# A change to a kernel

A Trainium2 kernel in raw Bass. Each change is traced through the code before it is run; then its result is given, and at the end why.

## The inputs

From the reference program:

~~~python
kernel_name = 'mk_xattn_ffn_d2_seqx_r8_c37d2c'
~~~

The reference program's inputs, by name, type and shape:

~~~text
x: float32 [2, 512, 128]
ctx_1024: float32 [2, 77, 128]
L0_xattn_ln_q_w: float32 [128]
L0_xattn_ln_q_b: float32 [128]
L0_xattn_ln_k_w: float32 [128]
L0_xattn_ln_k_b: float32 [128]
L0_xattn_ln_v_w: float32 [128]
L0_xattn_ln_v_b: float32 [128]
L0_xattn_Wq: float32 [128, 128]
L0_xattn_bq: float32 [128]
L0_xattn_Wk: float32 [128, 128]
L0_xattn_bk: float32 [128]
L0_xattn_Wv: float32 [128, 128]
L0_xattn_bv: float32 [128]
L0_xattn_Wo: float32 [128, 128]
L0_xattn_bo: float32 [128]
L0_ffn_gate_w: float32 [8, 128]
L0_ffn_gate_b: float32 [8]
L0_ffn_up_w: float32 [8, 408, 128]
L0_ffn_up_b: float32 [8, 408]
L0_ffn_gp_w: float32 [8, 408, 128]
L0_ffn_gp_b: float32 [8, 408]
L0_ffn_down_w: float32 [8, 128, 408]
L0_ffn_down_b: float32 [8, 128]
L1_ffn_wr: float32 [128, 8]
L1_ffn_br: float32 [8]
L1_ffn_w1: float32 [8, 128, 512]
L1_ffn_b1: float32 [8, 512]
L1_ffn_w2: float32 [8, 512, 128]
L1_ffn_b2: float32 [8, 128]
~~~

## The kernel

This version passes the check below. Parts that the changes do not touch are left out, as marked.

~~~python
from contextlib import ExitStack
import concourse.bass as bass
from concourse import mybir
F32 = mybir.dt.float32
BF16 = mybir.dt.bfloat16
I32 = mybir.dt.int32
U32 = mybir.dt.uint32
ALU = mybir.AluOpType
ACT = mybir.ActivationFunctionType
AX = mybir.AxisListType
P = 128
D = 128
B = 2
C = 8
CB = C // B
N = C * P
M = 77
H = 16
DH = D // H
HH = H // 2
W = HH * M
J = -(-W // P)
WP = J * P
OW = DH + 1
G = C * 2
E = 8
F0 = 408
K0 = 4
FB0 = F0 // K0
F1 = 512
K1 = 4
T0 = 2 * N // P + E - 1
T1 = N // P + E - 1
ALWAYS = (20, 12)
BI0 = 2 * F0 + D
BI1 = F1 + D
BIAS = E * (BI0 + BI1)
BC = BIAS // P
EPS = 1e-5
NEG = -3.0e38
CONST_PARTS = [("ident", P), ("headmask", H), ("blockmask", J * HH), ("sel", WP), ("before", P),
               ("ones", P), ("iota", P), ("rev", C * E), ("kstep", E * E), ("earlier", E * E),
               ("tstep", T0), ("tilecol", T0 * E), ("tokval", 2 * C * 3)]
FIRST_CONSTS = 4
RING = 6
WARM_TURN = 4
WARM_START = 14
WARM_KEYS = 0
WARM_SCORES = 0
WARM_TAIL = (2, 1)
WARM_RANK = 16
WARM_TABLE = 12
WARM_BETWEEN = 70
CONST_AT = {}
_at = 0
for _name, _n in CONST_PARTS:
    CONST_AT[_name] = (_at, _at + _n)
    _at += _n
CONSTS = _at
CONST_SPLIT = CONST_AT[CONST_PARTS[FIRST_CONSTS][0]][0]
VECS = ["lnqw", "lnqb", "lnkw", "lnkb", "lnvw", "lnvb", "bq", "bk", "bv"]
ROWS = D + 2 * E
def two_blocks(nc, x_in, ctx_in, wqkvo_in, vecs_in, rows_in, consts_in, gate_in, wgu_in,
               dw_in, w1_in, w2_in, bias_in, out):
    stack = ExitStack()
    with stack:
        def sb(name, shape, dt=F32):
            return stack.enter_context(nc.sbuf_tensor(name, shape, dt))
        def bank(name, columns=512):
            return stack.enter_context(nc.psum_tensor(name, [P, columns], F32))
        def sem(name):
            return stack.enter_context(nc.semaphore(name))
        rows0 = nc.dram_tensor("rows0", (N, D), F32).ap()
        back0 = nc.dram_tensor("back0", (2 * N, D), F32).ap()
        rows1 = nc.dram_tensor("rows1", (N, 2 * D), F32).ap()
        parts = nc.dram_tensor("parts", (3, BIAS), BF16).ap()
        x = sb("x", [P, C, D])
        ctx = sb("ctx", [M, B, D])
        wqkvo = sb("wqkvo", [P, 4, D])
        vecs = sb("vecs", [P, len(VECS)])
        rows = sb("rows", [P, ROWS])
        consts = sb("consts", [P, CONSTS])
        gate = sb("gate", [P, 2, E])
        wgu = sb("wgu", [P, E * 2 * F0])
        dw = sb("dw", [FB0, E * K0 * D])
        w1 = sb("w1", [P, E * F1])
        w2 = sb("w2", [P, E * K1 * D])
        bias = sb("bias", [P, BC])
        part = sb("part", [P, 3, BC], BF16)
        rest = sb("rest", [P, 2, BC])
        bias3 = sb("bias3", [3, BIAS], BF16)
        ones3 = sb("ones3", [3, P], BF16)
        stat = sb("stat", [P, C, 6])
        mv = sb("mv", [P, C, 2])
        rstd = sb("rstd", [P, C])
        cstat = sb("cstat", [M, B, 6])
        cmv = sb("cmv", [M, B, 2])
        crstd = sb("crstd", [M, B])
        xn = sb("xn", [P, C, D])
        cn = sb("cn", [M, B, D])
        xbo = sb("xbo", [P, C, D])
        xnT = sb("xnT", [P, N])
        cT = sb("cT", [P, B, M])
        ckT = sb("ckT", [P, B, M])
        cvT = sb("cvT", [P, B, M])
        qT = sb("qT", [P, N])
        kT = sb("kT", [P, B, M])
        v = sb("v", [M, B, D])
        kblk = sb("kblk", [P, B, H, M])
        vblk = sb("vblk", [P, B, 2, J, HH, OW])
        smax = sb("smax", [P, 2, HH])
        prob = sb("prob", [P, 3, WP])
        probT = sb("probT", [P, 2, WP])
        rsum = sb("rsum", [P, H])
        on = sb("on", [P, 2, D])
        onT = sb("onT", [P, 2, D])
        x1 = sb("x1", [P, C, D])
        stat1 = sb("stat1", [P, C, 6])
        mv1 = sb("mv1", [P, C, 2])
        rstd1 = sb("rstd1", [P, C])
        neghalf = sb("neghalf", [P, C])
        idle = sb("idle", [P, 1])
        idle_ones = sb("idle_ones", [P, P], BF16)
        xf = sb("xf", [P, C, D])
        xfT = sb("xfT", [P, 2, D])
        lg = sb("lg", [P, C, E])
        lg2 = sb("lg2", [P, C, E])
        key = sb("key", [P, C, E])
        top = sb("top", [P, 2, C])
        kmax = sb("kmax", [P, 2, C])
        pick = sb("pick", [P, 2, C, E], BF16)
        both = sb("both", [P, C, E], BF16)
        ex = sb("ex", [P, C, E])
        ex2 = sb("ex2", [P, C])
        wt = sb("wt", [P, 5, C])
        weight = sb("weight", [P, 2, C])
        ntl = sb("ntl", [P, E])
        over = sb("over", [P, E, E])
        base = sb("base", [P, E])
        ends = sb("ends", [P, E])
        place = sb("place", [P, C, E])
        slots = sb("slots", [P, 2, C, E])
        slot = sb("slot", [P, 2 * C], I32)
        lane = sb("lane", [P, 2 * C], I32)
        lanef = sb("lanef", [P, 2 * C])
        tilef = sb("tilef", [P, 2 * C])
        intile = sb("intile", [P, 2 * C, T0], BF16)
        tabv = prob[:, :, :].rearrange("p i w -> p (i w)")[:, 0:3 * C * T0].bitcast(BF16).rearrange(
            "p (q k t) -> p q k t", q=2 * C, k=3)
        counts = sb("counts", [P, 3 * P], BF16)
        onehot = probT[:, :, :].rearrange("p i w -> p (i w)")[:, 0:C * P].bitcast(BF16).rearrange(
            "p (q s) -> p q s", q=2 * C)
        slottok = sb("slottok", [P, T0])
        etile = sb("etile", [P, T0, E])
        esum = sb("esum", [P, T0])
        padrow = sb("padrow", [P, T0])
        expert = [sb(f"expert{l}", [P, t], I32) for l, t in enumerate((T0, T1))]
        token = [sb(f"token{l}", [P, t], U32) for l, t in enumerate((T0, T1))]
        used = [sb(f"used{l}", [P, 1], I32) for l in range(2)]
        dest = [sb(f"dest{l}", [P, t], U32) for l, t in enumerate((T0, T1))]
        xs = [sb(f"xs{i}", [P, 2 * D]) for i in range(RING)]
        xsT = [sb(f"xsT{i}", [P, P]) for i in range(2)]
        z = [sb(f"z{i}", [P, F0]) for i in range(2)]
        h = [sb(f"h{i}", [P, F1]) for i in range(2)]
        hT = [sb(f"hT{i}", [P, K1 * P]) for i in range(2)]
        keep = [sb(f"keep{i}", [P, D]) for i in range(4)]
        y = [sb(f"y{i}", [P, D]) for i in range(4)]
        x2n = xn
        x2T = xnT[:, :].rearrange("p (c t) -> p c t", c=C)
        x3T = qT[:, :].rearrange("p (c t) -> p c t", c=C)
        ybk = kblk[:, :, :, :].rearrange("p b h m -> p (b h m)")[:, 0:C * 2 * D].rearrange(
            "p (c j d) -> p c j d", c=C, j=2)
        x2 = wgu[:, 0:N].rearrange("p (c d) -> p c d", c=C)
        row1 = wgu[:, N:3 * N].rearrange("p (c j d) -> p c j d", c=C, j=2)
        prob2T = wgu[0:M, 3 * N:4 * N].rearrange("p (c t) -> p c t", c=C)
        prob2 = wgu[:, 4 * N:4 * N + C * M].rearrange("p (c m) -> p c m", c=C)
        stat2 = sb("stat2", [P, C, 6])
        mv2 = sb("mv2", [P, C, 2])
        rstd2 = sb("rstd2", [P, C])
        smax2 = sb("smax2", [P, C])
        ssum2 = sb("ssum2", [P, C])
        rsum2 = sb("rsum2", [P, C])
        stat3 = sb("stat3", [P, C, 6])
        mv3 = sb("mv3", [P, C, 2])
        rstd3 = sb("rstd3", [P, C])
        psS = [bank("psS0", 1024), bank("psS1", 1024)]
        psT = bank("psT", 1024)
        psO = bank("psO")
        psX = bank("psX")
        b0, b1, b2, b3 = psS[0][:, 0:512], psS[0][:, 512:1024], psS[1][:, 0:512], psS[1][:, 512:1024]
        b4, b5 = psT[:, 0:512], psT[:, 512:1024]
        mis_onT, mis_out, mis_xT = psX[:, 0:128], psX[:, 128:256], psX[:, 256:384]
        logit = psX[:, 384:448].rearrange("p (c e) -> p c e", e=E)
        def wait_past(eng, semaphore, count):
            if count > 0:
                eng.wait_ge(semaphore, count)
        def tiles_used(eng, l):
            eng.wait_ge(experts_ready[l], 1)
            return eng.value_load(used[l][0:1, 0:1], min_val=0, max_val=(T0, T1)[l])
        def cst(name, partitions=P):
            a, b = CONST_AT[name]
            return consts[0:partitions, a:b]
        def vec(name):
            i = VECS.index(name)
            return vecs[:, i:i + 1]
        ident = cst("ident")
        wq, wk, wv, wo = (wqkvo[:, i, :] for i in range(4))
        bo_row, gateb_row, br_row = rows[:, 0:D], rows[:, D:D + E], rows[:, D + E:D + 2 * E]
        x_in_s = [sem(f"x_loaded{b}") for b in range(B)]
        small_s = sem("attention_weights_loaded")
        rows_s = sem("row_vectors_loaded")
        ctx_s = sem("ctx_loaded")
        const_s = sem("first_consts_loaded")
        const2_s = sem("other_consts_loaded")
        counts_ready = sem("counts_ready")
        bias_s = sem("bias_loaded")
        parts_ready = sem("bias_parts_ready")
        parts_stored = sem("bias_parts_stored")
        bias3_s = sem("bias3_loaded")
        f0_w = sem("mixture0_weights_loaded")
        f1_w = sem("mixture1_weights_loaded")
        pool_step = sem("pool_step")
        var_ready = sem("variances_ready")
        rstd_ready = sem("rstd_ready")
        dve_step = sem("dve_step")
        xn_ready = sem("xn_ready")
        cn_ready = sem("cn_ready")
        ctxT_ps = sem("ctxT_in_psum")
        ctxT_ready = sem("ctxT_ready")
        xT_ps = sem("xT_in_psum")
        xnT_ready = sem("xnT_ready")
        idle_ones_ready = sem("idle_ones_ready")
        table_taken = sem("function_table_taken")
        k_ps = sem("k_in_psum")
        kT_ready = sem("kT_ready")
        v_ps = sem("v_in_psum")
        v_ready = sem("v_ready")
        vv_ps = sem("v_spread_in_psum")
        vblk_ready = sem("vblk_ready")
        q_ps = sem("q_in_psum")
        q_ready = sem("q_ready")
        kblk_ready = [sem(f"kblk_ready{b}") for b in range(B)]
        ones_column = sem("ones_columns_ready")
        xbo_ready = sem("xbo_ready")
        prob_zero = sem("prob_padding_zero")
        s_ps = sem("scores_in_psum")
        sub_ready = sem("scores_less_max_ready")
        exp_ready = sem("exp_ready")
# ... lines 249 to 304 left out
            def load_x(b):
                sp.dma_start(x[:, CB * b:CB * (b + 1), :],
                             x_in[b].rearrange("(c p) d -> p c d", p=P)).then_inc(x_in_s[b], 16)
# ... lines 308 to 331 left out
            def all_scattered(l):
                used_here = tiles_used(sp, l)
                with sp.If(used_here > ALWAYS[l]):
                    for i in range(4):
                        sp.wait_ge(scattered[l][i], 16 * len(range(i, (T0, T1)[l], 4)))
                with sp.Else():
                    for i in range(4):
                        sp.wait_ge(scattered[l][i], 16 * len(range(i, ALWAYS[l], 4)))
# ... lines 340 to 356 left out
            def root(r):
                if roots[0] == 0:
                    pool.wait_ge(pool_step, 1)
                roots[0] += 1
                pool.wait_ge(var_ready, roots[0])
                pool.tensor_tensor(r, r, neghalf[0:r.shape[0], 0:r.shape[1]], ALU.pow).then_inc(rstd_ready, 1)
# ... lines 363 to 394 left out
            def gather(l, t):
                source, width = ((rows0, D), (rows1, 2 * D))[l]
                pool.indirect_dma_start(xs[t % RING][:, 0:width], None, source,
                                        bass.IndirectOffsetOnAxis(ap=token[l][:, t:t + 1], axis=0)
                                        ).then_inc(gathered[l][t % RING], 16)
            def scatter(l, t):
                target = (back0, out)[l]
                pool.indirect_dma_start(target, bass.IndirectOffsetOnAxis(ap=dest[l][:, t:t + 1], axis=0),
                                        y[t % 4][:, :], None, bounds_check=target.shape[0] - 1,
                                        oob_is_err=False).then_inc(scattered[l][t % 4], 16)
# ... lines 405 to 436 left out
        def _(dve):
            steps = [0]
            def link(ins):
                steps[0] += 1
                ins.then_inc(dve_step, 1)
                dve.wait_ge(dve_step, steps[0])
# ... lines 443 to 456 left out
            def normal(target, source, m, r, c):
                n = source.shape[0]
                return dve.tensor_scalar(target, source[:, c, :], m[0:n, c, 0:1], r[0:n, c:c + 1],
                                         ALU.subtract, ALU.mult)
            def query_stats(b):
                dve.wait_ge(x_in_s[b], 16)
                stats(x[:, :, :], stat, mv, rstd, range(CB * b, CB * (b + 1)), extra=EPS)
            def query_rows(b):
                dve.wait_ge(rstd_ready, 2 + b)
                for c in range(CB * b, CB * (b + 1)):
                    normal(xn[:, c, :], x[:, :, :], mv, rstd, c).then_inc(xn_ready, 1)
            def queries(b, source):
                dve.wait_ge(q_ps, b + 1)
                dve.tensor_scalar(qT[:, 512 * b:512 * (b + 1)], source, vec("bq"), DH ** -0.5,
                                  ALU.add, ALU.mult).then_inc(q_ready, 1)
# ... lines 472 to 496 left out
            def values_as_rows():
                dve.tensor_copy(cT[:, :, :], raw[:, 1])
                dve.wait_ge(v_ps, 1)
                dve.tensor_copy(v[:, :, :], psO[0:M, 0:B * D].rearrange("p (b d) -> p b d", b=B)
                                ).then_inc(v_ready, 1)
            def values(b):
                mask = cst("blockmask").rearrange("p (j h) -> p j h", j=J).unsqueeze(3).broadcast_to([P, J, HH, DH])
                vv = psT[:, 0:J * D].rearrange("p (j s h c) -> p s j h c", j=J, s=2, h=HH)
                dve.wait_ge(vv_ps, b + 1)
                if b == 0:
                    dve.wait_ge(ones_column, 2 * B)
                for half in range(2):
                    last = dve.tensor_tensor(vblk[:, b, half, :, :, 0:DH], vv[:, half], mask, ALU.mult)
                last.then_inc(vblk_ready, 1)
            def scores(g):
                s = psS[g % 2][:, 0:W].rearrange("p (h m) -> p h m", h=HH)
                dve.wait_ge(s_ps, g + 1)
                link(dve.tensor_reduce(smax[:, g % 2, :], s, AX.X, ALU.max))
                if g == 0:
                    dve.wait_ge(prob_zero, 1)
                if g >= 3:
                    dve.wait_ge(pT_ps, g - 2)
                dve.tensor_tensor(prob[:, g % 3, 0:W].rearrange("p (h m) -> p h m", h=HH), s,
                                  smax[:, g % 2, :].unsqueeze(2).broadcast_to([P, HH, M]), ALU.subtract
                                  ).then_inc(sub_ready, 1)
            def heads(c):
                o = psO[:, 0:H * OW].rearrange("p (h w) -> p h w", h=H)
                dve.wait_ge(o_ps, 2 * c + 2)
                link(dve.reciprocal(rsum[:, :], o[:, :, DH]))
                if c >= 2:
                    dve.wait_ge(onT_ps, c - 1)
                dve.tensor_tensor(on[:, c % 2, :].rearrange("p (h w) -> p h w", h=H), o[:, :, 0:DH],
                                  rsum[:, :].unsqueeze(2).broadcast_to([P, H, DH]), ALU.mult
                                  ).then_inc(on_ready, 1)
            def residual(c):
                dve.wait_ge(out_ps, c + 1)
                if c % CB == 0:
                    dve.wait_ge(xbo_ready, c // CB + 1)
                dve.tensor_tensor(x1[:, c, :], mis_out, xbo[:, c, :], ALU.add).then_inc(x1_ready, 1)
                dve.wait_ge(x1_ready, c + 1)
                stats(x1[:, :, :], stat1, mv1, rstd1, range(c, c + 1))
            def rows_for_gate(c):
                dve.wait_ge(rstd_ready, 3 + c + 1)
                normal(xf[:, c, :], x1[:, :, :], mv1, rstd1, c).then_inc(xf_ready, 1)
# ... lines 541 to 560 left out
            def spread(chunked, *shape):
                return chunked.broadcast_to(list(shape))
# ... lines 563 to 644 left out
            def choice_weights():
                dve.wait_ge(ex_ready, 2)
                link(dve.tensor_reduce(wt[:, 0, :], ex[:, :, :], AX.X, ALU.add))
                link(dve.reciprocal(wt[:, 1, :], wt[:, 0, :]))
                link(dve.tensor_tensor(wt[:, 2, :], ex2[:, :], wt[:, 1, :], ALU.mult))
                link(dve.scalar_tensor_tensor(out=wt[:, 3, :], in0=wt[:, 1, :], scalar=1e-20, in1=wt[:, 2, :],
                                              op0=ALU.add, op1=ALU.add))
                link(dve.reciprocal(wt[:, 4, :], wt[:, 3, :]))
                for j in range(2):
                    last = dve.tensor_tensor(weight[:, j, :], wt[:, 1 + j, :], wt[:, 4, :], ALU.mult)
                link(last)
            route(0)
            choice_weights()
            def mix(l):
                tiles = (T0, T1)[l]
                rows_ = (FB0, P)[l]
                def step(n, tiles):
                    if l == 0 and n < tiles:
                        dve.wait_ge(up_ps[0], n + 1)
                        dve.wait_ge(z_up, n + 1)
                        dve.tensor_tensor(z[n % 2][:, :], (b1, b3)[n % 2][:, 0:F0], z[n % 2][:, :], ALU.mult
                                          ).then_inc(z_ready, 1)
                    if 1 <= n <= tiles:
# ... lines 668 to 692 left out
            def combine(b):
                dve.wait_ge(back_s[b], 16)
                for j, before in enumerate((x1, x2)):
                    for c in groups[b]:
                        last = dve.scalar_tensor_tensor(out=x2[:, c, :], in0=ybk[:, c, j, :],
                                                        scalar=weight[:, j, c:c + 1], in1=before[:, c, :],
                                                        op0=ALU.mult, op1=ALU.add)
                    link(last)
            def attending_stats(b):
                first_root[b] = stats(x2[:, :, :], stat2, mv2, rstd2, groups[b])
            def attending_rows(b):
                dve.wait_ge(rstd_ready, first_root[b])
                for c in groups[b]:
                    last = normal(x2n[:, c, :], x2[:, :, :], mv2, rstd2, c)
                last.then_inc(x2n_ready, 1)
            def less_max(b):
                s2 = (b2, b3)[b][:, 0:CB * M].rearrange("p (c m) -> p c m", m=M)
                dve.wait_ge(s2_ps, b + 1)
                link(dve.tensor_reduce(smax2[:, spans[b]], s2, AX.X, ALU.max))
                dve.tensor_tensor(prob2[:, spans[b], :], s2, smax2[:, spans[b]].unsqueeze(2).broadcast_to([P, CB, M]),
                                  ALU.subtract).then_inc(sub2_ready, 1)
            def row_sums(b):
                dve.wait_ge(exp2_ready, b + 1)
                link(dve.tensor_reduce(ssum2[:, spans[b]], prob2[:, spans[b], :], AX.X, ALU.add))
                link(dve.reciprocal(rsum2[:, spans[b]], ssum2[:, spans[b]]))
            def residual2(b):
                dve.wait_ge(o2_ps, b + 1)
                o2 = (psO, b3)[b][:, :].rearrange("p (c d) -> p c d", c=CB)
                for i, c in enumerate(groups[b]):
                    last = dve.scalar_tensor_tensor(out=row1[:, c, 1, :], in0=o2[:, i, :], scalar=rsum2[:, c:c + 1],
                                                    in1=x2[:, c, :], op0=ALU.mult, op1=ALU.add)
                link(last)
                second_root[b] = stats(row1[:, :, 1, :], stat3, mv3, rstd3, groups[b])
            def mixed_rows(b):
                dve.wait_ge(rstd_ready, second_root[b])
                for c in groups[b]:
                    last = normal(row1[:, c, 0, :], row1[:, :, 1, :], mv3, rstd3, c)
                last.then_inc(row1_ready, 1)
# ... lines 731 to 737 left out
            less_max(0)
            row_sums(0)
            less_max(1)
            residual2(0)
            row_sums(1)
            mixed_rows(0)
            residual2(1)
            mixed_rows(1)
            route(1)
            mix(1)
        @block.scalar
        def _(act):
            def gate_rows(c):
                act.wait_ge(xfT_ps, c + 1)
                if c >= 2:
                    act.wait_ge(logit_ps, c - 1)
                act.copy(xfT[:, c % 2, :], mis_xT).then_inc(xfT_ready, 1)
            def query_rows(b, source):
                act.wait_ge(xT_ps, b + 1)
                act.activation(xnT[:, 512 * b:512 * (b + 1)], source, ACT.Identity, bias=vec("lnqb"),
                               scale=vec("lnqw")).then_inc(xnT_ready, 1)
            def take_table(func):
                act.activation(idle[:, :], neghalf[:, 0:1], func).then_inc(table_taken, 1)
            act.wait_ge(pool_step, 1)
            take_table(ACT.Exp)
            act.wait_ge(small_s, 32)
            query_rows(0, b0)
            for g in range(G + 8):
                if g == 3:
                    query_rows(1, psX[:, :])
                if 2 <= g < G + 2:
                    act.wait_ge(pT_ps, g - 1)
                    if g >= 4:
                        act.wait_ge(o_ps, g - 3)
                    act.copy(probT[:, g % 2, :], psT[:, 0:WP]).then_inc(pT_ready, 1)
                if g < G:
                    act.wait_ge(sub_ready, g + 1)
                    act.activation(prob[:, g % 3, 0:W], prob[:, g % 3, 0:W], ACT.Exp).then_inc(exp_ready, 1)
                if g >= 5 and g % 2 == 1 and (g - 5) // 2 < C:
                    c = (g - 5) // 2
                    act.wait_ge(onT_ps, c + 1)
                    if c >= 2:
                        act.wait_ge(xfT_ps, c - 1)
                    if c >= 2:
                        act.wait_ge(out_ps, c - 1)
                    act.activation(onT[:, c % 2, :], mis_onT, ACT.Identity, bias=vec("bv")).then_inc(onT_ready, 1)
                if g >= 9 and g % 2 == 1 and (g - 9) // 2 < C:
                    gate_rows((g - 9) // 2)
            act.wait_ge(l_less[0], 1)
            act.activation(ex[:, :, :], lg2[:, :, :], ACT.Exp).then_inc(ex_ready, 1)
            act.wait_ge(l_less[0], 2)
            act.activation(ex2[:, :], top[:, 1, :], ACT.Exp).then_inc(ex_ready, 1)
            act.wait_ge(table_taken, 1)
            take_table(ACT.Silu)
            def mix(l):
                tiles = (T0, T1)[l]
                def take(n):
                    act.wait_ge(xsT_ps[l], n + 1)
                    wait_past(act, up_ps[l], n - 1)
                    act.copy(xsT[n % 2][:, :], psX[:, 0:P]).then_inc(xsT_ready[l], 1)
                    if l == 1:
                        wait_past(act, y_ready[1], n - 3)
                        act.copy(keep[n % 4][:, :], xs[n % RING][:, D:2 * D]).then_inc(kept, 1)
                def step(n, tiles):
                    if n + 1 < tiles:
                        take(n + 1)
                    if n < tiles:
                        wait_past(act, hT_ps[l], n - 1)
                        if l == 0:
                            act.wait_ge(up_half, n + 1)
                            act.copy(z[n % 2][:, :], (b0, b2)[n % 2][:, 0:F0]).then_inc(z_up, 1)
                            act.wait_ge(z_ready, n + 1)
                            act.activation(h[n % 2][:, 0:F0], z[n % 2][:, :], ACT.Silu).then_inc(h_ready[0], 1)
                        else:
                            act.wait_ge(up_ps[1], n + 1)
                            act.activation(h[n % 2][:, :], (b0, b1)[n % 2], ACT.Gelu).then_inc(h_ready[1], 1)
                used_here = tiles_used(act, l)
                take(0)
                for n in range(ALWAYS[l]):
                    step(n, tiles)
                with act.If(used_here > ALWAYS[l]):
                    for n in range(ALWAYS[l], tiles + 2):
                        step(n, tiles)
            mix(0)
            act.wait_ge(table_taken, 2)
            take_table(ACT.Exp)
            def attending_rows(b):
                act.wait_ge(x2T_ps, b + 1)
                act.copy(x2T[:, CB * b:CB * (b + 1), :].rearrange("p c t -> p (c t)"), (b0, b1)[b]
                         ).then_inc(x2T_ready, 1)
            def exponentials(b):
                act.wait_ge(sub2_ready, b + 1)
                p2 = prob2[:, CB * b:CB * (b + 1), :].rearrange("p c m -> p (c m)")
                act.activation(p2, p2, ACT.Exp, scale=float(D) ** -0.5).then_inc(exp2_ready, 1)
            def probabilities(b):
                act.wait_ge(p2T_ps, b + 1)
                act.copy(prob2T[:, CB * b:CB * (b + 1), :].rearrange("m c t -> m (c t)"), (b4, b5)[b][0:M, :]
                         ).then_inc(p2T_ready, 1)
            def gate_rows2(b):
                act.wait_ge(x3T_ps, b + 1)
                act.copy(x3T[:, CB * b:CB * (b + 1), :].rearrange("p c t -> p (c t)"), (b0, b1)[b]
                         ).then_inc(x3T_ready, 1)
            attending_rows(0)
            attending_rows(1)
            exponentials(0)
            probabilities(0)
            exponentials(1)
            probabilities(1)
            act.wait_ge(table_taken, 3)
            take_table(ACT.Gelu)
            gate_rows2(0)
            gate_rows2(1)
            mix(1)
        @block.tensor
        def _(pe):
            def keep_warm(n, bank=b4):
                for i in range(n):
                    pe.matmul(bank[:, :].rearrange("p (k t) -> p k t", k=4), idle_ones[:, :],
                              idle_ones[:, :].unsqueeze(1).broadcast_to([P, 4, P]), start=True, stop=True)
            def query_rows(b, target):
                pe.wait_ge(xn_ready, CB * (b + 1))
                for c in range(CB):
                    last = pe.transpose(target[:, P * c:P * (c + 1)], xn[:, CB * b + c, :], ident)
                last.then_inc(xT_ps, 1)
            def queries(b, target):
                pe.wait_ge(xnT_ready, b + 1)
                pe.matmul(target, wq, xnT[:, 512 * b:512 * (b + 1)], start=True, stop=True).then_inc(q_ps, 1)
            pe.wait_ge(idle_ones_ready, 1)
            keep_warm(WARM_START)
            pe.wait_ge(const_s, 16)
            pe.wait_ge(cn_ready, B)
            for source, k in ((cn, 0), (ctx, 1)):
                for b in range(B):
                    i = k * B + b
                    last = pe.transpose(b5[:, i * M:(i + 1) * M], source[:, b, :], ident[0:M, 0:M])
                last.then_inc(ctxT_ps, 1)
            query_rows(0, b0)
            pe.wait_ge(small_s, 32)
            keep_warm(WARM_KEYS)
            pe.wait_ge(ctxT_ready, 1)
            pe.matmul(psX[:, 0:B * M], wk, ckT[:, :, :].rearrange("p b m -> p (b m)"), start=True, stop=True
                      ).then_inc(k_ps, 1)
            queries(0, b2)
            def values(b):
                pe.wait_ge(v_ready, 1)
                if b:
                    pe.wait_ge(vblk_ready, b)
                for j in range(J):
                    last = pe.matmul(psT[:, P * j:P * (j + 1)], cst("sel", M)[:, P * j:P * (j + 1)], v[:, b, :],
                                     start=True, stop=True)
                last.then_inc(vv_ps, 1)
            def scores(g):
                c, s = g // 2, g % 2
                b = c // CB
                if g in (0, G // 2):
                    pe.wait_ge(q_ready, b + 1)
                    pe.wait_ge(kblk_ready[b], 1)
                if g == 1:
                    pe.wait_ge(kblk_ready[0], 2)
                if g >= 2:
                    pe.wait_ge(sub_ready, g - 1)
                keys = kblk[:, b, HH * s:HH * (s + 1), :].rearrange("p h m -> p (h m)")
                pe.matmul(psS[g % 2][:, 0:512], qT[:, P * c:P * (c + 1)], keys[:, 0:512], start=True, stop=True)
                pe.matmul(psS[g % 2][:, 512:W], qT[:, P * c:P * (c + 1)], keys[:, 512:W], start=True, stop=True
                          ).then_inc(s_ps, 1)
            def turn(g):
                pe.wait_ge(exp_ready, g + 1)
                if g >= 1:
                    pe.wait_ge(pT_ready, g)
                else:
                    pe.wait_ge(vblk_ready, B)
                for j in range(J):
                    last = pe.transpose(psT[:, P * j:P * (j + 1)], prob[:, g % 3, P * j:P * (j + 1)], ident)
                last.then_inc(pT_ps, 1)
            def attend(g):
                c, s = g // 2, g % 2
                pe.wait_ge(pT_ready, g + 1)
                if s == 0 and c >= 1:
                    pe.wait_ge(on_ready, c)
                for j in range(J):
                    ha, hb = P * j // M, min((P * (j + 1) - 1) // M, HH - 1) + 1
                    a = OW * (HH * s + ha)
                    last = pe.matmul(psO[:, a:a + OW * (hb - ha)], probT[:, g % 2, P * j:P * (j + 1)],
                                     vblk[:, c // CB, s, j, ha:hb, :].rearrange("p h w -> p (h w)"),
                                     start=(j == 0), stop=(j == J - 1), skip_group_check=True)
                last.then_inc(o_ps, 1)
            keep_warm(WARM_SCORES, b3)
            for g in range(G + 9):
                if g < G:
                    scores(g)
                elif g < G + 4:
                    keep_warm(WARM_TAIL[0], b0)
                else:
                    keep_warm(WARM_TAIL[1], b0)
                if g == 0:
                    pe.wait_ge(ctxT_ready, 2)
                    for i in range(B):
                        last = pe.matmul(psO[0:M, i * D:(i + 1) * D], cvT[:, i, :], wv, start=True, stop=True)
                    last.then_inc(v_ps, 1)
                if g == 1:
                    values(0)
                    values(1)
                if 2 <= g < G + 2:
                    turn(g - 2)
                if 3 <= g < G + 3:
                    attend(g - 3)
                if g == 3:
                    query_rows(1, psX[:, :])
                if g == 3:
                    queries(1, psX[:, :])
                c = (g - 5) // 2
                if g >= 5 and g % 2 == 1 and c < C:
                    pe.wait_ge(on_ready, c + 1)
                    pe.wait_ge(q_ready, B)
                    if c >= 1:
                        pe.wait_ge(x1_ready, c)
                    pe.transpose(mis_onT, on[:, c % 2, :], ident).then_inc(onT_ps, 1)
                c = (g - 9) // 2
                if g >= 9 and g % 2 == 1 and c < C:
                    pe.wait_ge(xf_ready, c + 1)
                    pe.wait_ge(x1_ready, min(c + 2, C))
                    pe.transpose(mis_xT, xf[:, c, :], ident).then_inc(xfT_ps, 1)
                c = (g - 10) // 2
                if g >= 10 and g % 2 == 0 and c < C:
                    pe.wait_ge(xfT_ready, c + 1)
                    if c + 2 < C:
                        pe.wait_ge(onT_ready, c + 3)
                    pe.matmul(logit[:, c, :], xfT[:, c % 2, :], gate[:, 0, :], start=True, stop=True
                              ).then_inc(logit_ps, 1)
                c = (g - 6) // 2
                if g >= 6 and g % 2 == 0 and c < C:
                    pe.wait_ge(onT_ready, c + 1)
                    pe.matmul(mis_out, onT[:, c % 2, :], wo, start=True, stop=True).then_inc(out_ps, 1)
            def route(l):
                chosen = both[:, :, :] if l == 0 else pick[:, 0, :, :]
                before, ones = counts[:, 0:P], counts[:, P:2 * P]
                pe.wait_ge(counts_ready, 1)
                pe.wait_ge(pick_ready[l], 1)
                pe.matmul(b0[:, 0:C * E], before, chosen.rearrange("p c e -> p (c e)"), start=True, stop=False,
                          skip_group_check=True)
                for s in range(1, C):
                    pe.matmul(b0[:, s * E:C * E], ones, chosen[:, 0:C - s, :].rearrange("p c e -> p (c e)"),
                              start=False, stop=(s == C - 1), skip_group_check=True)
                for c in range(C):
                    last = pe.matmul(b1[:, 0:E], ones, chosen[:, c, :], start=(c == 0), stop=(c == C - 1))
                last.then_inc(rank_ps[l], 1)
                keep_warm(WARM_RANK)
                pe.wait_ge(spread_ready[l], 1)
                q, tiles = ((2 * C, T0), (C, T1))[l]
                for i in range(q):
                    pe.wait_ge(onehot_ready[l], i + 1)
                    last = pe.matmul(b5[:, 0:3 * tiles].rearrange("p (k t) -> p k t", k=3), onehot[:, i, :],
                                     tabv[:, i, :, 0:tiles], start=(i == 0), stop=(i == q - 1))
                last.then_inc(table_ps[l], 1)
                pe.wait_ge(experts_ready[l], 1)
                keep_warm(WARM_TABLE)
            def mix(l):
                tiles = (T0, T1)[l]
                its = {}
                def choose(n):
                    its[n] = pe.value_load(expert[l][0:1, n:n + 1], min_val=0, max_val=E - 1)
                def take(n):
                    pe.wait_ge(gathered[l][n % RING], (n // RING + 1) * 16)
                    wait_past(pe, xsT_ready[l], n)
                    pe.transpose(psX[:, 0:P], xs[n % RING][:, 0:D], ident
                                 ).then_inc(xsT_ps[l], 1)
                def up(n):
                    e = its[n]
                    pe.wait_ge(xsT_ready[l], n + 1)
                    wait_past(pe, (z_ready, h_ready[1])[l], n - 1)
                    if l == 0:
                        for k, target in enumerate(((b0, b1), (b2, b3))[n % 2]):
                            pe.matmul(target[:, 0:F0], xsT[n % 2][:, :], wgu[:, bass.ds(e * (2 * F0) + (1 - k) * F0, F0)],
                                      start=True, stop=False)
                            last = pe.matmul(target[:, 0:F0], ones3[:, :], bias3[:, bass.ds(e * BI0 + (1 - k) * F0, F0)],
                                             start=False, stop=True)
                            if k == 0:
                                last.then_inc(up_half, 1)
                    else:
                        target = (b0, b1)[n % 2]
                        pe.matmul(target, xsT[n % 2][:, :], w1[:, bass.ds(e * F1, F1)], start=True, stop=False)
                        last = pe.matmul(target, ones3[:, :], bias3[:, bass.ds(e * BI1 + E * BI0, F1)],
                                         start=False, stop=True)
                    last.then_inc(up_ps[l], 1)
                def turn(n):
                    pe.wait_ge(h_ready[l], n + 1)
                    wait_past(pe, hT_ready[l], n)
                    f = (FB0, P)[l]
                    for k in range(K0):
                        last = pe.transpose(b4[0:f, P * k:P * (k + 1)], h[n % 2][:, f * k:f * (k + 1)], ident)
                    last.then_inc(hT_ps[l], 1)
                def down(n):
                    e = its[n]
                    pe.wait_ge(hT_ready[l], n + 1)
                    wait_past(pe, y_ready[l], n)
                    f = (FB0, P)[l]
                    target = psO[:, 0:D]
                    w, stride, b_at = ((dw, K0 * D, e * BI0 + 2 * F0), (w2, K1 * D, e * BI1 + (E * BI0 + F1)))[l]
                    for k in range(K0):
                        pe.matmul(target, hT[n % 2][0:f, P * k:P * (k + 1)], w[:, bass.ds(e * stride + k * D, D)],
                                  start=(k == 0), stop=False)
                    pe.matmul(target, ones3[:, :], bias3[:, bass.ds(b_at, D)], start=False, stop=True
                              ).then_inc(y_ps[l], 1)
                def step(n, tiles):
                    if n + 1 < tiles:
                        take(n + 1)
                    if n < tiles:
                        up(n)
                    if 1 <= n <= tiles:
                        turn(n - 1)
                    if n + 1 < tiles:
                        choose(n + 1)
                    if 2 <= n <= tiles + 1:
                        down(n - 2)
                pe.wait_ge((f0_w, f1_w)[l], (48, 32)[l])
                used_here = tiles_used(pe, l)
                choose(0)
                take(0)
                for n in range(ALWAYS[l]):
                    step(n, tiles)
                with pe.If(used_here > ALWAYS[l]):
                    for n in range(ALWAYS[l], tiles + 2):
                        step(n, tiles)
                with pe.Else():
                    for n in range(ALWAYS[l], ALWAYS[l] + 2):
                        step(n, ALWAYS[l])
                    for n in range(ALWAYS[l] + 1, tiles):
                        pe.wait_ge(gathered[l][n % RING], (n // RING + 1) * 16)
            route(0)
            pe.wait_ge(bias3_s, 16)
            pe.wait_ge(pool_step, 4)
            mix(0)
            keep_warm(WARM_BETWEEN)
            for b in range(B):
                pe.wait_ge(x2n_ready, b + 1)
                for c in range(CB):
                    last = pe.transpose((b0, b1)[b][:, P * c:P * (c + 1)], x2n[:, CB * b + c, :], ident)
                last.then_inc(x2T_ps, 1)
                keep_warm(WARM_TURN)
                pe.wait_ge(x2T_ready, b + 1)
                for c in range(CB):
                    last = pe.matmul((b2, b3)[b][:, M * c:M * (c + 1)], x2T[:, CB * b + c, :], cT[:, b, :],
                                     start=True, stop=True)
                last.then_inc(s2_ps, 1)
                keep_warm(WARM_TURN)
            for b in range(B):
                pe.wait_ge(exp2_ready, b + 1)
                for c in range(CB):
                    last = pe.transpose((b4, b5)[b][0:M, P * c:P * (c + 1)], prob2[:, CB * b + c, :], ident)
                last.then_inc(p2T_ps, 1)
                pe.wait_ge(p2T_ready, b + 1)
                for c in range(CB):
                    last = pe.matmul((psO, b3)[b][:, D * c:D * (c + 1)], prob2T[:, CB * b + c, :], ctx[:, b, :],
                                     start=True, stop=True)
                last.then_inc(o2_ps, 1)
            for b in range(B):
                pe.wait_ge(row1_ready, b + 1)
                for c in range(CB):
                    last = pe.transpose((b0, b1)[b][:, P * c:P * (c + 1)], row1[:, CB * b + c, 0, :], ident)
                last.then_inc(x3T_ps, 1)
                keep_warm(WARM_TURN)
                pe.wait_ge(x3T_ready, b + 1)
                for c in range(CB * b, CB * (b + 1)):
                    pe.matmul(logit[:, c, :], x3T[:, c, :], gate[:, 1, :], start=True, stop=True
                              ).then_inc(logit1_ps, 1)
            route(1)
            mix(1)
def constant_table():
    import numpy as np
    p = np.arange(P)[:, None]
    parts = {}
    parts["ident"] = np.eye(P)
    parts["headmask"] = p // DH == np.arange(H)[None, :]
    j, hh = np.arange(J)[:, None], np.arange(HH)[None, :]
    flat = P * j[None] + p[:, :, None]
    parts["blockmask"] = flat // M == hh[None]
    sel = np.zeros((P, WP))
    sel[np.arange(W) % M, np.arange(W)] = 1
    parts["sel"] = sel
    parts["before"] = p < np.arange(P)[None, :]
    parts["ones"] = np.ones((P, P))
    e = np.arange(E)
    one = np.ones((P, 1))
    parts["rev"] = one * np.tile(E - e, C)[None]
    parts["kstep"] = one * np.tile(P * e, E)[None]
    parts["earlier"] = one * (e[None, :] < e[:, None]).reshape(1, -1)
    parts["iota"] = one * np.arange(P)[None]
    parts["tstep"] = one * (P * np.arange(T0))[None]
    parts["tilecol"] = one * np.repeat(np.arange(T0), E)[None]
    q = np.arange(2 * C)[None, :]
    parts["tokval"] = np.stack([P * (q % C) + 0 * p, q // C + 1 + 0 * p, p + 0 * q], 2)
    return np.concatenate([parts[name].reshape(P, n) for name, n in CONST_PARTS], 1).astype(np.float32)
def kernel(**inputs):
    import numpy as np
    import concourse.bacc as bacc
    from concourse.bass_utils import run_bass_kernel_spmd
    a = {k: np.asarray(val) for k, val in inputs.items()}
    f0, f1, x0 = "L0_ffn_", "L1_ffn_", "L0_xattn_"
    arrays = {
        "x": a["x"],
        "ctx": a["ctx_1024"],
        "wqkvo": np.stack([a[x0 + w] for w in ("Wq", "Wk", "Wv", "Wo")], 1),
# ... lines 1140 to 1153 left out
    aps = [nc.dram_tensor(k, val.shape, mybir.dt.from_np(val.dtype), kind="ExternalInput").ap()
           for k, val in arrays.items()]
    out = nc.dram_tensor("out", (N, D), F32, kind="ExternalOutput").ap()
# ... lines 1157 to 1160 left out
~~~

## The check

Each version is built for the chip and then run in the instruction-level simulator with its race detector on. The run must end, and the outputs must be finite and agree with the reference within bounds. A version can fail by a data race, a semaphore race, a deadlock, NaN or inf, wrong values, a read of memory that it has not written, or a refusal by the build. The simulator fills memory that was never written with NaN and refuses most reads of bytes that still belong to an earlier tile. The race detector takes semaphore waits and drains, with what follows from them, as order. Queue order serves between TensorE's matmuls and transposes, except in the row-tile case below; on another engine it does not order a compute instruction's write after an earlier compute instruction's read, whatever the distance. It also counts as data races, when nothing orders them, two engines on one PSUM bank and 32-partition quadrant, reads included; two matmuls from different row tiles of one tiling mode into one bank and quadrant; and two Pool instructions in which different Q7 cores both read or both write the same 16 partitions, the cores being counted from each operand's start partition. A wait on an engine's compute instruction covers its earlier compute instructions. Most reads of SBUF or PSUM bytes last written under another tensor's name are refused, padding included.

## Change 1, to the kernel above

~~~diff
--- before.py
+++ after.py
@@ -43,9 +43,10 @@
                ("tstep", T0), ("tilecol", T0 * E), ("tokval", 2 * C * 3)]
 FIRST_CONSTS = 4
 RING = 6
+WARM_VALUES = 3
 WARM_TURN = 4
 WARM_START = 14
-WARM_KEYS = 0
+WARM_KEYS = 2
 WARM_SCORES = 0
 WARM_TAIL = (2, 1)
 WARM_RANK = 16
@@ -935,7 +936,9 @@
                         last = pe.matmul(psO[0:M, i * D:(i + 1) * D], cvT[:, i, :], wv, start=True, stop=True)
                     last.then_inc(v_ps, 1)
                 if g == 1:
+                    keep_warm(WARM_VALUES, b3)
                     values(0)
+                    keep_warm(WARM_VALUES, b3)
                     values(1)
                 if 2 <= g < G + 2:
                     turn(g - 2)
~~~

### Trace

1. The diff, hunk by hunk.
 - Constants: a new `WARM_VALUES = 3`, and `WARM_KEYS` goes from 0 to 2. The existing call `keep_warm(WARM_KEYS)` now issues two matmuls into its default bank `b4`, which is `psT[:, 0:512]`.
 - PE loop, `g == 1`: `keep_warm(WARM_VALUES, b3)` is added before `values(0)` and again before `values(1)`. Bank `b3` is `psS[1][:, 512:1024]`. No semaphore, wait, shape or tensor is added.

2. Operands of the added matmuls. The output `bank[:, :].rearrange("p (k t) -> p k t", k=4)` is 4 x 128 = 512 fp32 = 2 KiB, one bank. The moving operand is `idle_ones` broadcast to [P, 4, P], the stationary one is `idle_ones` [P, P] bf16. Both are legal for TensorE. `pe.wait_ge(idle_ones_ready, 1)` comes before every use, so the bytes are covered just as for the `WARM_START` matmuls.

3. `WARM_KEYS` = 2: does anyone hold `b4` at that point? The PE stream is: 14 warm matmuls into `b4`, transposes of `cn` and `ctx` into `b5[:, i * M:(i + 1) * M]` (columns 0 to 307 of the other half of `psT`), `query_rows(0, b0)`, `pe.wait_ge(small_s, 32)`, then the two new ones into `b4`. The DVE evacuation that follows `ctxT_ps` concerns `b5`, a different 2 KiB bank. The first useful data in `b4` comes from `values(0)`, `psT[:, P * j:P * (j + 1)]` with `start=True`, later on the same TensorE queue. The Trainium skill (PSUM page) says matmuls start and complete in program order, so PSUM writes land in issue order. This place closes.

4. Who uses `b3` around `g == 1`? W = HH * M = 8 * 77 = 616 and J = 5. In `scores(g)` for g = 1, PE runs `pe.matmul(psS[g % 2][:, 0:512], ...)` into `b2`, then `pe.matmul(psS[g % 2][:, 512:W], ...)` into columns 512 to 615 of `psS[1]`. Those are columns 0 to 103 of `b3`. The second matmul carries `.then_inc(s_ps, 1)`, bringing `s_ps` to 2.

5. The reader is DVE `scores(1)`: `s = psS[g % 2][:, 0:W]`, `dve.wait_ge(s_ps, g + 1)` with value 2, then `tensor_reduce(smax[:, 1, :], s, ...)`, and after it the subtraction into `prob[:, 1, 0:W]`, which reads `s` again and raises `sub_ready` to 2. Both reads cover `b3` columns 0 to 103 on all 128 partitions.

6. Question: does PE wait for that reader before the added matmuls? Trip g = 0: `scores(0)` into `psS[0]`, then the v matmuls into `psO`. Trip g = 1: `scores(1)` first waits for `kblk_ready[0]` >= 2 and writes `psS[1]`, then straight into `keep_warm(WARM_VALUES, b3)`. The wait that guards `psS[1]` against overwriting is `pe.wait_ge(sub_ready, g - 1)` in `scores(g)`. At g = 3 it asks for 2, two trips later. At g = 1 `if g >= 2` is false, so not even `sub_ready` 1 is asked. Between the `s_ps` increment to 2 and the first warm matmul there is no wait at all.

7. Could an earlier wait give the order? Anything PE waited on before `scores(1)` precedes the increment to `s_ps` = 2, and DVE reads only after that increment. No earlier wait can therefore cover this read. The three warm matmuls write all 512 columns of `b3` on 128 partitions while the DVE read is free to run. That is a write against a read of the same bytes, and also two engines on one bank and quadrant. The skill's PSUM page reports `PSUM_COLLISION` for such a pair.

8. The second call, after `values(0)`: `values(0)` waits `v_ready` >= 1 only, set by the DVE copy of `v`. `values(1)` waits `vblk_ready` >= 1, after the second warm group. Neither names `sub_ready`, and whatever the DVE call order is (its lines are left out), the first group is unordered already.

9. Values: the warm product is a sum of `idle_ones` over 128 partitions with `start=True`, overwriting the scores of head 6's tail and head 7 for chunk 0, second half. If the writes land before DVE's reads, those scores are lost and the outputs are finite but wrong. That outcome depends on timing; the missing order does not.

10. Other uses of the name: `keep_warm(WARM_SCORES, b3)` stands before the loop with count 0 and before `scores(1)`, so it adds nothing. The tail calls into `b0` are unchanged.

11. Weighing. The `WARM_KEYS` change is closed by the separate bank. The first `b3` warm group races with DVE's reads of `psS[1][:, 512:616]` on every schedule, since nothing orders them. Wrong values would be a consequence and rank below. The forecast is a data race on PSUM.

Verdict before the run: it fails with a data race (chance of passing: 2 in 100).

### Result

The version failed with a data race.

~~~text
PsumBankConflict: PSUM bank conflict (core 0): DVE READ(psS1) and the earlier PE WRITE(psS1) both use PSUM bank 3, partitions 0-31, and nothing orders them: the earlier instruction is PE instruction #43 and engine DVE is only synchronized with PE instructions through #32.
Prior Instruction I-1964 :  PE Matmult out=[dt.float32@psS1_set+512:[[1024, 128], [1, 512]]] in=[dt.bfloat16@idle_ones_set:[[128, 128], [0, 4], [1, 128]], dt.bfloat16@idle_ones_set:[[128, 128], [1, 128]]] start_tensor_calc=True stop_tensor_calc=True tile_size=(128, 128) tile_position=(0, 0) 
Current Instruction I-600 : DVE TensorReduce wait:S[scores_in_psum]>=2 out=[dt.float32@smax_set+8:[[16, 128], [1, 8]]] in=[dt.float32@psS1_set:[[1024, 128], [77, 8], [1, 77]]] op=AluOpType.max axis=AxisListType.X  update:S[dve_step]++1
~~~

## Trying a fix

Steps 6 and 7 found it: bank 3 is `b3`, #32 the increment of `s_ps` to 2, I-600 DVE's waiting reduce. Counting puts #33 to #35 before `values(0)` and #41 to #43 after it: both groups race, and each needs a bank with no pending reader.

~~~diff
--- before.py
+++ after.py
@@ -937,7 +937,7 @@
                     last.then_inc(v_ps, 1)
                 if g == 1:
-                    keep_warm(WARM_VALUES, b3)
+                    keep_warm(WARM_VALUES)
                     values(0)
-                    keep_warm(WARM_VALUES, b3)
+                    keep_warm(WARM_VALUES, psO[:, :])
                     values(1)
                 if 2 <= g < G + 2:
~~~

Before `values(0)`, `b4` holds only warm products, and `values(0)` overwrites it in queue order. After it, `psO` is free: its wait on `v_ready` covers DVE's copy of `v`, and `attend(0)` later restarts that bank with `start=(j == 0)`. No wait is added, so no deadlock arises. The remaining risk is a left-out reader of `b4` or `psO`, which looks unlikely. Chance of passing: 93 in 100.

The patched version passed the check.

The pass confirms that both groups, in `b4` before `values(0)` and `psO` after it, meet no unordered reader. Every added matmul stays and no wait is added, so the patch cures the fault and gives up only the choice of `b3`. The two moves were not tested apart, the message named only the second group, and that no left-out line has an unordered access to `b4` or `psO` there was a guess, which the pass bears out. The patched version was not run on a chip.

## Why change 1 failed

The deciding rule is the check's: a PE write and a DVE read of one PSUM bank and quadrant need an order between them. Before the change, PE's next write to `psS[1]` after `scores(1)` was `scores(3)`, whose `pe.wait_ge(sub_ready, g - 1)` follows DVE's reads.

By the Trainium skill's PSUM page a run on a chip goes wrong if the two overlap: `PSUM_COLLISION`, status 1004, bad reads. A warm write that lands first also replaces the scores. Not run on a chip.

The trace in hindsight. The forecast was right; steps 6 and 7 decided it. Step 6 dwells on the first group, while the message names a write of the second, which step 8 leaves open with the unprinted DVE call order. Step 3's claim about the evacuation of `b5` rests on left-out lines (the definition of `raw`). The pass of the patched version, which keeps `WARM_KEYS = 2` and puts the first group in `b4` too, supports step 3 that such writes to `b4` are harmless. The wrong values in step 9 were not run to an output.

To carry over. When filler matmuls are added to a PSUM bank, find the last read or write of the same bank and quadrants by another engine, and a PE wait, placed before the filler, that comes after that access, directly or through other waits; a guard at the bank's next real use comes too late. Where no such wait exists, add one, or choose a bank whose last access by another engine an earlier wait already covers.
